# A change to a kernel

A Trainium2 kernel in raw Bass. Each change is traced through the code before it is run; then its result is given, and at the end why.

## The inputs

From the reference program:

~~~python
kernel_name = 'mk_dlrm_tower_d1_rec_r8_18cb6b'
~~~

The reference program's inputs, by name, type and shape:

~~~text
dense_ctx: float32 [2048, 16]
ids: int32 [2048, 32]
tbl_0: float32 [125000, 16]
tbl_1: float32 [12500, 16]
tbl_2: float32 [1000, 16]
tbl_3: float32 [1000, 16]
tbl_4: float32 [12500, 16]
tbl_5: float32 [1250, 16]
tbl_6: float32 [125000, 16]
tbl_7: float32 [12500, 16]
tbl_8: float32 [1000, 16]
tbl_9: float32 [1250, 16]
tbl_10: float32 [1250, 16]
tbl_11: float32 [1000, 16]
tbl_12: float32 [1250, 16]
tbl_13: float32 [1250, 16]
tbl_14: float32 [1250, 16]
tbl_15: float32 [125000, 16]
tbl_16: float32 [1000, 16]
tbl_17: float32 [125000, 16]
tbl_18: float32 [1250, 16]
tbl_19: float32 [12500, 16]
tbl_20: float32 [12500, 16]
tbl_21: float32 [1000, 16]
tbl_22: float32 [1000, 16]
tbl_23: float32 [12500, 16]
tbl_24: float32 [125000, 16]
tbl_25: float32 [12500, 16]
tbl_26: float32 [1250, 16]
tbl_27: float32 [1250, 16]
tbl_28: float32 [1000, 16]
tbl_29: float32 [125000, 16]
tbl_30: float32 [1000, 16]
tbl_31: float32 [12500, 16]
W_top1: float32 [208, 512]
b_top1: float32 [512]
W_top2: float32 [512, 256]
b_top2: float32 [256]
W_top3: float32 [256, 1]
L0_rec_W0: float32 [32, 32, 64]
L0_rec_W1: float32 [32, 64, 64]
L0_rec_W2: float32 [32, 64, 64]
~~~

## The kernel

This version passes the check below.

~~~python
from contextlib import ExitStack
import concourse.bass as bass
import numpy as np
from concourse import mybir
FP32 = mybir.dt.float32
BF16 = mybir.dt.bfloat16
I32 = mybir.dt.int32
U32 = mybir.dt.uint32
ACT = mybir.ActivationFunctionType
ALU = mybir.AluOpType
AXIS = mybir.AxisListType
B, M, D, K = 2048, 32, 16, 64
NB = 128
BT = B // NB
BLK = 512
BLOCKS = B * D // BLK
PAIRS = BLOCKS // 2
H1, H2, ND = 512, 256, 16
ST = 5
GT = 4
UNITS = BLOCKS * GT
OFF = 6
LAST = UNITS + OFF
KEPT = 10
PARTS = [(1, 32, 96), (0, 0, 32), (0, 96, 128)]
BUFS = {1: 3, 2: 2}
MADE = GT
EARLY = 24
WARM = 16
TURN_AT = {1: (1, 3), 2: (3, 0), 4: (0, 0)}
SUMS_AT = {1: [(2, 1), (4, 0), (4, 3), (5, 1), (5, 3)], 2: [(3, 2), (4, 0), (4, 2), (5, 0), (5, 2)]}
L0_AT = {1: [(4, 1), (4, 3), (5, 1), (5, 3), (6, 1)], 2: [(4, 1), (4, 3), (5, 1), (5, 3), (6, 1)]}
X1_AT = {1: (6, 2), 2: (6, 2)}
for later in range(3, PAIRS):
    TURN_AT.setdefault(later, (-1, 1))
    SUMS_AT[later] = [(0, 2) if later == 4 else (0, 0), (1, 1), (2, 2), (4, 0), (4, 3)]
    L0_AT[later] = [(3, 0), (3, 2), (4, 2), (5, 0), (5, 2)]
    X1_AT[later] = (6, 0)
def places(table):
    at = {}
    for p, where in table.items():
        for t, (o, i) in enumerate(where if isinstance(where, list) else [where]):
            at[8 * (p - 1) + o, i] = (p, t)
    return at
TURNS, SUMS, L0S, X1S = (places(table) for table in (TURN_AT, SUMS_AT, L0_AT, X1_AT))
SPLIT_AT = {1: (9, 10), 2: (4, 5)}
for later in range(3, BT):
    SPLIT_AT[later] = (1, 4)
PIECES = 9
GROUPS = [(2 * g, 2) for g in range(7)] + [(14, 1), (15, 1)]
LAST_GROUP = len(GROUPS) - 1
WIDEST = 2 * NB
def pieces_at():
    at = {}
    for g, (first, tiles) in enumerate(GROUPS[:-1]):
        ready = 16 * (first + tiles - 1) + 31
        for q in range(PIECES):
            if g < LAST_GROUP - 2:
                at[ready + (4 * q if q < 8 else 30), 2] = (g, q)
            elif g == LAST_GROUP - 2:
                at[ready + q, 2] = (g, q)
            else:
                at[ready - 5 + q, 2] = (g, q)
    return at
PIECES_AT = pieces_at()
HALF = BLK // 2
def x2_at():
    at = {}
    for s in range(BLOCKS):
        at[(4 * s + OFF - 2, 3) if s % 2 == 0 and s >= 4 else (4 * s + OFF - 1, 0)] = s
    return at
X2S = x2_at()
def halved(layer, s):
    return (layer, s) in ((1, 0), (2, BLOCKS - 1))
def tower(nc, dense_t, ids, tables, w_top1, b_top1, w_top2, b_top2, w_top3, w0_pairs, w0_all, w1, w2,
          sel_sums, identity, x0_rows, out):
    with ExitStack() as ctx:
        def sb(name, shape, dt=FP32):
            return ctx.enter_context(nc.sbuf_tensor(name, shape, dt))
        def pb(name, shape):
            return ctx.enter_context(nc.psum_tensor(name, shape, FP32))
        def sem(name):
            return ctx.enter_context(nc.semaphore(name))
        ident_b = sb("ident_b", [128, 128], BF16)
        sums = sb("sums", [128, ST, 128], BF16)
        u = sb("u", [128, ST + 1, K])
        wk = {1: sb("w1s", [128, 16, K]), 2: sb("w2s", [128, 16, K])}
        wt_a = sb("wt_a", [128, H1])
        wt_b = sb("wt_b", [K + ND + 1, H1])
        wt2 = sb("wt2", [128, H1 // 128, H2])
        wt3 = sb("wt3", [128, H2 // 128])
        bt2 = sb("bt2", [128, H2 // 128])
        idx = sb("idx", [128, BT, M], I32)
        emb = [sb(f"emb{i}", [128, M, D]) for i in range(2)]
        parts = sb("parts", [128, D, 4, M], BF16)
        rest = sb("rest", [128, D, M])
        x0 = [sb(f"x0_{i}", [128, 2, BLK], BF16) for i in range(2)]
        sq = [sb(f"sq{i}", [128, 2, BLK]) for i in range(2)]
        prod = {l: sb(f"prod{l}", [128, BUFS[l], GT, BLK]) for l in (1, 2)}
        kept = sb("kept", [128, KEPT, GT, BLK])
        zin = sb("zin", [128, 6, BLK])
        x3f = sb("x3f", [128, 4, BLK])
        x3 = x3f[0:K, :, :]
        fields = [x3f[96:128, 2 * i:2 * i + 2, :] for i in range(2)]
        z12 = sb("z12", [128, 2, WIDEST])
        z3d = sb("z3d", [K + ND + 1, 2, WIDEST])
        h1 = sb("h1", [128, H1 // 128, WIDEST])
        h2 = sb("h2", [128, H2 // 128, WIDEST])
        y = sb("y", [128, BT])
        y_last = sb("y_last", [1, NB])
        rows = MADE * GT
        flat = prod[1][:, :, :, :].rearrange("p a b n -> p (a b n)")
        pairs_in = flat[:, 0:2 * (ST + 1) * K].rearrange("p (a t k) -> p a t k", a=2, t=ST + 1)
        at = 2 * (ST + 1) * K
        all_in = flat[0:M, at:at + 2 * M * K].rearrange("p (m k) -> p m k", k=K)
        at += 2 * M * K
        wsum = flat[0:M, at:at + K]
        at += K
        ident = flat[:, at:at + 128]
        flat = prod[2][:, :, :, :].rearrange("p a b n -> p (a b n)")
        sums_raw = flat[:, 0:ST * 128].rearrange("p (t c) -> p t c", c=128)
        twice = flat[:, ST * 128:ST * 128 + (ST + 1) * K].rearrange("p (t k) -> p t k", k=K)
        pick = flat[:, 1024:1024 + rows * 64].bitcast(BF16).rearrange("p (b c) -> p b c", c=128)
        xp1 = pb("xp1", [128, BLK])
        accs = pb("accs", [128, 2, BLK])
        acc0 = pb("acc0", [128, BLK])
        wide = pb("wide", [128, 2, BLK])
        xe = pb("xe", [128, 2, BLK])
        xp = {1: xp1[:, :], 2: xe[:, 0, :]}
        exch = xe[:, 1, :]
        s_ids0 = sem("ids_first_loaded")
        s_ids = sem("ids_loaded")
        s_const = sem("consts_loaded")
        s_w0 = sem("w0_loaded")
        s_w12 = sem("w12_loaded")
        s_wtop = sem("wtop_loaded")
        s_early = sem("early_fields_gathered")
        s_gather = [sem(f"gathered{i}") for i in range(2)]
        s_sel = sem("selectors_ready")
        s_dense = [sem(f"dense_loaded{i}") for i in range(2)]
        s_wadd = sem("w0_added")
        s_u = sem("u_ready")
        s_pick = sem("row_selectors_ready")
        s_zero = sem("fourth_place_zero")
        s_high0 = sem("first_high_ready")
        s_rest0 = sem("first_rest_ready")
        s_mid0 = sem("first_middle_ready")
        s_low0 = sem("first_low_ready")
        s_turn0 = sem("first_turned")
        s_x0a = sem("first_block_turned_copied")
        s_x0b = sem("second_block_turned_copied")
        s_sum0 = sem("first_sums_ready")
        s_sq0 = sem("first_squares_ready")
        s_made = sem("row_made")
        s_madea = sem("row_kept_by_act")
        s_madeb = sem("row_kept_by_dve")
        s_high = sem("high_ready")
        s_rest = sem("rest_ready")
        s_mid = sem("middle_ready")
        s_low = sem("low_ready")
        s_wide = sem("wide_ready")
        s_took = sem("wide_taken")
        s_fields0 = sem("first_fields_copied")
        s_l0 = sem("l0_tile_done")
        s_fields = sem("fields_copied")
        s_stored = [sem(f"fields_stored{i}") for i in range(2)]
        s_kept = [sem(f"rows_kept{i}") for i in range(KEPT)]
        s_prod = {1: sem("prod1_ready"), 2: sem("prod2_ready")}
        s_done = {1: sem("unit1_done"), 2: sem("unit2_done")}
        s_x = {1: sem("x1_ready"), 2: sem("x2_ready")}
        s_xz = {1: sem("x1_taken"), 2: sem("x2_taken"), 3: sem("x3_taken")}
        s_zp = sem("z12_pair_added")
        s_zt = sem("z12_folding")
        s_z12 = sem("z12_ready")
        s_z3p = sem("z3_pair_added")
        s_z3t = sem("z3_folding")
        s_z3 = sem("z3_ready")
        s_z3l = sem("z3_last_folding")
        s_ev = sem("event_ready")
        s_taken = sem("event_taken")
        s_out = sem("out_stored")
        sum_banks = [wide, xe, accs, xe, accs]
        row_banks = [wide[:, 0, :], wide[:, 1, :], xe[:, 0, :], xe[:, 1, :], accs[:, 1, :]]
        by_dve = (1, 3)
        early, late = slice(0, EARLY), slice(EARLY, M)
        first_splits = [(slice(0, D), early), (slice(0, D // 2), late), (slice(D // 2, D), late)]
        def act_rows(b):
            return b - sum(r < b for r in by_dve)
        block = ctx.enter_context(nc.Block())
        @block.sync
        def _(sp):
            sp.dma_start(idx[:, 0, :], ids[0:NB, :]).then_inc(s_ids0, 16)
            sp.dma_start(ident, identity).then_inc(s_const, 16)
            sp.dma_start(sums_raw, sel_sums).then_inc(s_const, 16)
            sp.dma_start(idx[:, 1:BT, :], ids[NB:B, :].rearrange("(t p) f -> p t f", p=NB)).then_inc(s_ids, 16)
            for l, w in ((1, w1), (2, w2)):
                for lo, r in ((0, 0), (32, 1), (64, 1), (96, 0)):
                    sp.dma_start(wk[l][lo:lo + 32, :, :],
                                 w.rearrange("(r t) h k -> r h t k", r=2)[r, lo % 64:lo % 64 + 32])\
                        .then_inc(s_w12, 16)
            sp.dma_start(wt_a[:, :], w_top1[0:2 * K, :]).then_inc(s_wtop, 16)
            sp.dma_start(wt_b[0:K + ND, :], w_top1[2 * K:3 * K + ND, :]).then_inc(s_wtop, 16)
            sp.dma_start(wt_b[K + ND:K + ND + 1, :], b_top1.rearrange("(a n) -> a n", a=1)).then_inc(s_wtop, 16)
            sp.dma_start(wt2[:, :, :], w_top2.rearrange("(k p) n -> p k n", p=128)).then_inc(s_wtop, 16)
            sp.dma_start(wt3[:, :], w_top3.rearrange("(k p) n -> p (k n)", p=128),
                         allow_slow_non_contiguous=True).then_inc(s_wtop, 16)
            sp.dma_start(bt2[:, :], b_top2.rearrange("(k p) -> p k", p=128),
                         allow_slow_non_contiguous=True).then_inc(s_wtop, 16)
            def keep_rows(n):
                s, g = n // 4, n % 4
                if n >= KEPT:
                    sp.wait_ge(s_prod[2], n - KEPT + 1)
                for r, lo, hi in PARTS:
                    row = 16 * r + GT * g
                    sp.dma_start(
                        kept[lo:hi, n % KEPT, :, :].rearrange("p a n -> p (a n)"),
                        x0_rows[s // 2, s % 2:s % 2 + 1, row:row + GT, :].rearrange("j m n -> j (m n)")
                        .to_broadcast([hi - lo, GT * BLK])).then_inc(s_kept[n % KEPT], 16)
            def store_y(g):
                first, tiles = GROUPS[g]
                if g < LAST_GROUP:
                    sp.wait_ge(s_taken, 7 * g + 7)
                    sp.dma_start(out.rearrange("(t p) one -> p (t one)", p=NB)[:, first:first + tiles],
                                 y[:, first:first + tiles], allow_slow_non_contiguous=True).then_inc(s_out, 16)
                else:
                    sp.wait_ge(s_taken, 7 * g + 4)
                    sp.dma_start(out.rearrange("b one -> one b")[:, first * NB:B], y_last[:, :]).then_inc(s_out, 16)
            sp.wait_ge(s_fields0, 1)
            sp.dma_start(x0_rows[0].rearrange("j m n -> m j n"), fields[0]).then_inc(s_stored[0], 16)
            for n in range(MADE, UNITS):
                if n % 8 == 0 or n == MADE:
                    p = n // 8
                    sp.wait_ge(s_stored[p % 2], 16 * (p // 2 + 1))
                keep_rows(n)
            for g in range(len(GROUPS)):
                store_y(g)
            sp.wait_ge(s_out, 16 * len(GROUPS))
        @block.gpsimd
        def _(pool):
            def gather(t, lo, hi):
                if lo == 0 and t == 2:
                    pool.wait_ge(s_high0, len(first_splits))
                    pool.wait_ge(s_rest0, len(first_splits))
                elif lo == 0 and t > 2:
                    pool.wait_ge(s_high, t - 2)
                    pool.wait_ge(s_rest, t - 2)
                for m in range(lo, hi):
                    pool.indirect_dma_start(
                        emb[t % 2][:, m, :], None, tables[m],
                        bass.IndirectOffsetOnAxis(ap=idx[:, t, m:m + 1].bitcast(U32), axis=0)
                    ).then_inc(s_early if t == 0 and m < EARLY else s_gather[t % 2], 16)
            def split_rest(t):
                pool.wait_ge(s_high, t)
                pool.tensor_tensor(rest[:, :, :], emb[t % 2][:, :, :].rearrange("p m d -> p d m"),
                                   parts[:, :, 0, :], ALU.subtract).then_inc(s_rest, 1)
            def split_low(t):
                pool.wait_ge(s_mid, t)
                pool.tensor_tensor(parts[:, :, 2, :], rest[:, :, :], parts[:, :, 1, :],
                                   ALU.subtract).then_inc(s_low, 1)
            def z12_pair(pair):
                a = 2 * (pair % 3)
                pool.wait_ge(s_xz[1], 2 * pair + 2)
                pool.wait_ge(s_xz[2], 2 * pair + 2)
                pool.tensor_tensor(zin[:, a, :], zin[:, a, :], zin[:, a + 1, :], ALU.add).then_inc(s_zp, 1)
            def z12_fold(t):
                a, b = 2 * (2 * t % 3), 2 * ((2 * t + 1) % 3)
                pool.wait_ge(s_zp, 2 * t + 2)
                pool.tensor_tensor(zin[:, a, :], zin[:, a, :], zin[:, b, :], ALU.add).then_inc(s_zt, 1)
                pool.wait_ge(s_zt, 2 * t + 1)
                pool.tensor_tensor(zin[:, a, 0:2 * NB], zin[:, a, 0:2 * NB], zin[:, a, 2 * NB:4 * NB],
                                   ALU.add).then_inc(s_zt, 1)
                pool.wait_ge(s_zt, 2 * t + 2)
                g = [i for i, (first, tiles) in enumerate(GROUPS) if first <= t < first + tiles][0]
                c = (t - GROUPS[g][0]) * NB
                if g >= 2:
                    pool.wait_ge(s_ev, 7 * (g - 2) + 4)
                pool.tensor_tensor(z12[:, g % 2, c:c + NB], zin[:, a, 0:NB], zin[:, a, NB:2 * NB],
                                   ALU.add).then_inc(s_z12, 1)
            def z3_pair(pair):
                a = 2 * (pair % 2)
                pool.wait_ge(s_xz[3], 2 * pair + 2)
                pool.tensor_tensor(x3[:, a, :], x3[:, a, :], x3[:, a + 1, :], ALU.add).then_inc(s_z3p, 1)
            def z3_last_but_one():
                pool.wait_ge(s_z3p, PAIRS - 1)
                pool.wait_ge(s_xz[3], BLOCKS - 1)
                pool.tensor_tensor(x3[:, 0, :], x3[:, 0, :], x3[:, 2, :], ALU.add).then_inc(s_z3t, 1)
                pool.wait_ge(s_z3t, 2 * BT - 1)
                pool.tensor_tensor(x3[:, 0, 0:2 * NB], x3[:, 0, 0:2 * NB], x3[:, 0, 2 * NB:4 * NB],
                                   ALU.add).then_inc(s_z3t, 1)
                pool.wait_ge(s_z3t, 2 * BT)
                pool.tensor_tensor(x3[:, 0, 0:NB], x3[:, 0, 0:NB], x3[:, 0, NB:2 * NB], ALU.add).then_inc(s_z3t, 1)
            def z3_fold(t):
                pool.wait_ge(s_z3p, 2 * t + 2)
                pool.tensor_tensor(x3[:, 0, :], x3[:, 0, :], x3[:, 2, :], ALU.add).then_inc(s_z3t, 1)
                pool.wait_ge(s_z3t, 2 * t + 1)
                pool.tensor_tensor(x3[:, 0, 0:2 * NB], x3[:, 0, 0:2 * NB], x3[:, 0, 2 * NB:4 * NB],
                                   ALU.add).then_inc(s_z3t, 1)
                pool.wait_ge(s_z3t, 2 * t + 2)
                g = [i for i, (first, tiles) in enumerate(GROUPS) if first <= t < first + tiles][0]
                c = (t - GROUPS[g][0]) * NB
                if g >= 2:
                    pool.wait_ge(s_ev, 7 * (g - 2) + 4)
                pool.tensor_tensor(z3d[0:K, g % 2, c:c + NB], x3[:, 0, 0:NB], x3[:, 0, NB:2 * NB],
                                   ALU.add).then_inc(s_z3, 1)
            pool.wait_ge(s_ids0, 16)
            gather(0, 0, M)
            pool.wait_ge(s_ids, 16)
            for k, (ready, count) in enumerate(((s_turn0, 2), (s_x[1], 1), (s_prod[1], 4), (s_prod[1], 6))):
                pool.wait_ge(ready, count)
                gather(1, k * M // 4, (k + 1) * M // 4)
            split_rest(1)
            split_low(1)
            done = 0
            for n in range(10, LAST):
                t = n // 16 + 1
                if 2 <= t < BT and n % 16 == SPLIT_AT[t][0] + 1:
                    split_rest(t)
                if 2 <= t < BT and n % 16 == SPLIT_AT[t][1] + 1:
                    split_low(t)
                due = min(13 * (n - 9) // 4, M + 5 * (n - 19) // 2, M + 2 * (n - 5), M * (BT - 2))
                due = max(due, done)
                if due > done:
                    pool.wait_ge(s_prod[1], n)
                for k in range(done, due):
                    gather(2 + k // M, k % M, k % M + 1)
                done = due
                if n % 8 == 2:
                    z12_pair(n // 8 - 1)
                if n % 16 == 2 and n >= 18:
                    z12_fold(n // 16 - 1)
                if n % 8 == 7 and n >= 15 and n // 8 - 1 < PAIRS - 1:
                    z3_pair(n // 8 - 1)
                if n % 16 == 7 and n >= 23 and n // 16 - 1 < BT - 1:
                    z3_fold(n // 16 - 1)
            z3_last_but_one()
        @block.scalar
        def _(act):
            act.dma_start(pairs_in, w0_pairs).then_inc(s_w0, 16)
            act.dma_start(all_in, w0_all).then_inc(s_w0, 16)
            def load_dense(g):
                first, tiles = GROUPS[g]
                if g >= 2:
                    act.wait_ge(s_ev, 7 * (g - 2) + 4)
                act.dma_start(z3d[K:K + ND + 1, g % 2, 0:tiles * NB],
                              dense_t[:, first * NB:(first + tiles) * NB]).then_inc(s_dense[g % 2], 16)
            def split_first_high(k):
                d, m = first_splits[k]
                if k == 0:
                    act.wait_ge(s_early, 16 * EARLY)
                elif k == 1:
                    act.wait_ge(s_gather[0], 16 * (M - EARLY))
                nc.scalar.copy(parts[:, d, 0, m], emb[0][:, m, d].rearrange("p m d -> p d m")).then_inc(s_high0, 1)
            def split_first_mid(k):
                d, m = first_splits[k]
                act.wait_ge(s_rest0, k + 1)
                nc.scalar.copy(parts[:, d, 1, m], rest[:, d, m]).then_inc(s_mid0, 1)
            def first_square(t):
                if t >= 2:
                    act.wait_ge(s_l0, t - 1)
                act.wait_ge(s_sum0, t + 1)
                n = 2 if t < ST - 1 else 1
                nc.scalar.activation(sq[t % 2][:, 0:n, :], sum_banks[t][:, 0:n, :], ACT.Square).then_inc(s_sq0, 1)
            def keep_made(b):
                act.wait_ge(s_made, b + 1)
                nc.scalar.copy(kept[:, b // GT, b % GT, :], row_banks[b % len(row_banks)]).then_inc(s_madea, 1)
            def split_high(t):
                tile0 = M - EARLY if t % 2 == 0 else M
                act.wait_ge(s_gather[t % 2], 16 * (tile0 + M * (t // 2)))
                nc.scalar.copy(parts[:, :, 0, :], emb[t % 2][:, :, :].rearrange("p m d -> p d m"))\
                    .then_inc(s_high, 1)
            def split_mid(t):
                act.wait_ge(s_rest, t)
                nc.scalar.copy(parts[:, :, 1, :], rest[:, :, :]).then_inc(s_mid, 1)
            def take_x0(p):
                act.wait_ge(s_wide, 6 * (p - 1) + 1)
                nc.scalar.copy(x0[p % 2][:, :, :], wide[:, :, :]).then_inc(s_took, 1)
            def square(p, t):
                k = ST * p + t
                if k >= 2:
                    act.wait_ge(s_l0, k - 1)
                act.wait_ge(s_wide, 6 * (p - 1) + 2 + t)
                if t == 0:
                    if p >= 2:
                        act.wait_ge(s_stored[p % 2], 16 * (p // 2))
                    nc.scalar.copy(fields[p % 2], wide[0:M, :, :]).then_inc(s_fields, 1)
                n = 2 if t < ST - 1 else 1
                nc.scalar.activation(sq[k % 2][:, 0:n, :], wide[:, 0:n, :], ACT.Square).then_inc(s_took, 1)
                if t == 0:
                    act.wait_ge(s_fields, p)
                    act.dma_start(x0_rows[p].rearrange("j m n -> m j n"), fields[p % 2])\
                        .then_inc(s_stored[p % 2], 16)
            def take_x1(s):
                j = s % 2
                act.wait_ge(s_l0, ST * (s // 2 + 1))
                if s:
                    act.wait_ge(s_prod[1], 4 * s)
                src = acc0[64 * j:64 * j + 64, :]
                nc.scalar.activation(xp[1][0:64, :], src, ACT.Relu)
                nc.scalar.activation(xp[1][64:128, :], src, ACT.Relu).then_inc(s_x[1], 1)
                if s == 0:
                    for b in range(GT, rows):
                        keep_made(b)
                if s >= 6:
                    act.wait_ge(s_z12, (s - 6) // 4 + 1)
                nc.scalar.activation(zin[0:64, s % 6, :], src, ACT.Relu).then_inc(s_xz[1], 1)
            def take_x2(s):
                act.wait_ge(s_done[1], 4 * s + 4)
                if s:
                    act.wait_ge(s_prod[2], 4 * s)
                if halved(1, s):
                    src = [(accs[64 * c:64 * c + 64, s % 2, 0:HALF], slice(HALF * c, HALF * c + HALF))
                           for c in range(2)]
                else:
                    src = [(accs[0:64, s % 2, :], slice(0, BLK))]
                for half in range(2):
                    for bank, cols in src:
                        last = nc.scalar.activation(xp[2][64 * half:64 * half + 64, cols], bank, ACT.Relu)
                last.then_inc(s_x[2], 1)
                if s >= 6:
                    act.wait_ge(s_z12, (s - 6) // 4 + 1)
                for bank, cols in src:
                    last = nc.scalar.activation(zin[64:128, s % 6, cols], bank, ACT.Relu)
                last.then_inc(s_xz[2], 1)
            def take_x3(s):
                act.wait_ge(s_done[2], 4 * s + 4)
                if s >= 4:
                    act.wait_ge(s_z3, s // 4)
                if halved(2, s):
                    for c in range(2):
                        last = nc.scalar.activation(x3[:, s % 4, HALF * c:HALF * c + HALF],
                                                    accs[64 * c:64 * c + 64, s % 2, 0:HALF], ACT.Relu)
                else:
                    last = nc.scalar.activation(x3[:, s % 4, :], accs[64:128, s % 2, :], ACT.Relu)
                last.then_inc(s_xz[3], 1)
            def take_event(g, e):
                first, tiles = GROUPS[g]
                n = tiles * NB
                act.wait_ge(s_ev, 7 * g + e + 1)
                if e < 4:
                    nc.scalar.activation(h1[:, e, 0:n], exch[:, 0:n], ACT.Relu).then_inc(s_taken, 1)
                elif e < 6:
                    nc.scalar.activation(h2[:, e - 4, 0:n], exch[:, 0:n], ACT.Relu,
                                         bias=bt2[:, e - 4:e - 3]).then_inc(s_taken, 1)
                else:
                    nc.scalar.copy(y[:, first:first + tiles], exch[:, 0:tiles]).then_inc(s_taken, 1)
                if e == 3 and g + 2 < len(GROUPS):
                    load_dense(g + 2)
            def take_last(e):
                act.wait_ge(s_ev, 7 * LAST_GROUP + e + 1)
                if e == 0:
                    nc.scalar.activation(h1[:, :, 0:NB], exch[:, :].rearrange("p (c n) -> p c n", n=NB),
                                         ACT.Relu).then_inc(s_taken, 1)
                elif e < 3:
                    nc.scalar.activation(h2[:, e - 1, 0:NB], wide[:, e - 1, 0:NB], ACT.Relu,
                                         bias=bt2[:, e - 1:e]).then_inc(s_taken, 1)
                else:
                    nc.scalar.copy(y_last[:, :], exch[0:1, 0:NB]).then_inc(s_taken, 1)
            load_dense(0)
            load_dense(1)
            split_first_high(0)
            split_first_mid(0)
            split_first_high(1)
            split_first_high(2)
            split_first_mid(1)
            split_first_mid(2)
            act.wait_ge(s_turn0, 1)
            nc.scalar.copy(x0[0][:, 0, :], wide[:, 0, :]).then_inc(s_x0a, 1)
            for t in range(ST):
                first_square(t)
            for b in range(GT):
                if b not in by_dve:
                    keep_made(b)
            take_x1(0)
            act.wait_ge(s_wtop, 16 * 6)
            for n in range(LAST):
                for i in range(GT):
                    t = n // 16 + 1
                    if i == 1 and t < BT and n % 16 == SPLIT_AT[t][0]:
                        split_high(t)
                    if i == 1 and t < BT and n % 16 == SPLIT_AT[t][1]:
                        split_mid(t)
                    if (n, i) in X2S:
                        take_x2(X2S[n, i])
                    if n % 4 == (OFF + 4) % 4 and i == 0 and n >= OFF + 4:
                        take_x3((n - OFF - 4) // 4)
                    if (n, i) in TURNS:
                        take_x0(TURNS[n, i][0])
                    if (n, i) in SUMS:
                        square(*SUMS[n, i])
                    if n % 8 == 2 and i == 0 and n + 2 < UNITS:
                        take_x1((n + 2) // 4)
                    if (n, i) in X1S:
                        take_x1(2 * X1S[n, i][0])
                    if (n, i) in PIECES_AT:
                        g, q = PIECES_AT[n, i]
                        if q < 4 or q == 8:
                            take_event(g, min(q, 6))
                        elif q % 2:
                            take_event(g, 4 + (q - 4) // 2)
            take_x3(BLOCKS - 1)
            for e in range(4):
                take_last(e)
        @block.vector
        def _(dve):
            dve.wait_ge(s_const, 16 * 2)
            nc.vector.tensor_copy(sums[:, :, :], sums_raw).then_inc(s_sel, 1)
            nc.vector.tensor_copy(ident_b[:, :], ident).then_inc(s_sel, 1)
            dve.wait_ge(s_sel, 1)
            for c in range(2):
                field = sums[:, ST - 1, M + 16 * c:M + 16 * c + 2 * rows].rearrange("p (a b) -> p b a", a=2)
                nc.vector.tensor_copy(pick[:, :, 64 * c:64 * c + 64].rearrange("p b (a q) -> p b a q", a=2),
                                      field.unsqueeze(3).to_broadcast([128, rows, 2, 32])).then_inc(s_pick, 1)
            nc.vector.memset(parts[:, :, 3, :], 0.0).then_inc(s_zero, 1)
            dve.wait_ge(s_w0, 16 * 2)
            nc.vector.tensor_tensor(twice, pairs_in[:, 0, :, :], pairs_in[:, 1, :, :], ALU.add)\
                .then_inc(s_wadd, 1)
            nc.vector.tensor_reduce(wsum, all_in.rearrange("p m k -> p k m"), AXIS.X, ALU.add).then_inc(s_wadd, 1)
            dve.wait_ge(s_wadd, 2)
            nc.vector.tensor_scalar(u[:, :, :], twice, 0.5, None, ALU.mult).then_inc(s_wadd, 1)
            dve.wait_ge(s_wadd, 3)
            nc.vector.scalar_tensor_tensor(u[0:M, 0, :], wsum, -0.5, twice[0:M, 0, :], ALU.mult, ALU.add)\
                .then_inc(s_u, 1)
            def split_first_rest(k):
                d, m = first_splits[k]
                dve.wait_ge(s_high0, k + 1)
                nc.vector.tensor_tensor(rest[:, d, m], emb[0][:, m, d].rearrange("p m d -> p d m"),
                                        parts[:, d, 0, m], ALU.subtract).then_inc(s_rest0, 1)
            def split_first_low(k):
                d, m = first_splits[k]
                dve.wait_ge(s_mid0, k + 1)
                nc.vector.tensor_tensor(parts[:, d, 2, m], rest[:, d, m], parts[:, d, 1, m],
                                        ALU.subtract).then_inc(s_low0, 1)
            def keep_made(b):
                dve.wait_ge(s_made, b + 1)
                nc.vector.tensor_copy(kept[:, b // GT, b % GT, :], row_banks[b % len(row_banks)])\
                    .then_inc(s_madeb, 1)
            def z3_last():
                dve.wait_ge(s_xz[3], BLOCKS)
                nc.vector.tensor_tensor(x3[:, 3, 0:2 * NB], x3[:, 3, 0:2 * NB], x3[:, 3, 2 * NB:4 * NB],
                                        ALU.add).then_inc(s_z3l, 1)
                dve.wait_ge(s_z3l, 1)
                nc.vector.tensor_tensor(x3[:, 3, 0:NB], x3[:, 3, 0:NB], x3[:, 3, NB:2 * NB],
                                        ALU.add).then_inc(s_z3l, 1)
                dve.wait_ge(s_z3l, 2)
                dve.wait_ge(s_z3t, 2 * BT + 1)
                g = LAST_GROUP
                dve.wait_ge(s_ev, 7 * (g - 2) + 4)
                dve.wait_ge(s_z3, BT - 1)
                nc.vector.tensor_tensor(z3d[0:K, g % 2, 0:NB], x3[:, 3, 0:NB], x3[:, 0, 0:NB],
                                        ALU.add).then_inc(s_z3, 1)
            def products(layer, q):
                if q % 4 == 0:
                    dve.wait_ge(s_x[layer], q // 4 + 1)
                if layer == 1:
                    if q < MADE:
                        dve.wait_ge(s_madea, act_rows(GT * (q + 1)))
                        dve.wait_ge(s_madeb, len(by_dve))
                    else:
                        loads = q // KEPT + (q % KEPT >= MADE)
                        dve.wait_ge(s_kept[q % KEPT], 48 * loads)
                if q >= BUFS[layer]:
                    dve.wait_ge(s_done[layer], q - BUFS[layer] + 1)
                nc.vector.tensor_tensor(prod[layer][:, q % BUFS[layer], :, :], kept[:, q % KEPT, :, :],
                                        xp[layer][:, :].unsqueeze(1).to_broadcast([128, GT, BLK]),
                                        ALU.mult).then_inc(s_prod[layer], 1)
            split_first_rest(0)
            split_first_low(0)
            split_first_rest(1)
            split_first_rest(2)
            split_first_low(1)
            split_first_low(2)
            dve.wait_ge(s_turn0, 2)
            nc.vector.tensor_copy(x0[0][:, 1, :], wide[:, 1, :]).then_inc(s_x0b, 1)
            dve.wait_ge(s_sq0, 1)
            nc.vector.tensor_copy(fields[0], wide[0:M, :, :]).then_inc(s_fields0, 1)
            for b in by_dve:
                keep_made(b)
            for n in range(LAST):
                if n < UNITS:
                    products(1, n)
                if n >= OFF:
                    products(2, n - OFF)
            z3_last()
        @block.tensor
        def _(pe):
            mm = nc.tensor.matmul
            def turn_block(p, j):
                for i in range(4):
                    d = 8 * (p % 2) + 2 * i + j
                    last = mm(wide[:, j, i * NB:(i + 1) * NB], parts[:, d, :, :].rearrange("p a m -> p (a m)"),
                              ident_b[:, :], start=True, stop=True)
                return last
            def turn(p):
                if p == 1:
                    pe.wait_ge(s_low0, 3)
                    pe.wait_ge(s_madea, act_rows(rows))
                else:
                    pe.wait_ge(s_low, p // 2)
                    pe.wait_ge(s_took, 6 * (p - 1))
                turn_block(p, 0)
                turn_block(p, 1).then_inc(s_wide, 1)
            def sum_block(p, t, j, bank):
                for c in range(2):
                    last = mm(bank[64 * c:64 * c + 64, :], sums[:, t, 64 * c:64 * c + 64], x0[p % 2][:, j, :],
                              start=True, stop=True)
                return last
            def sum_last(p, bank):
                for j in range(2):
                    last = mm(bank[64 * j:64 * j + 64, :], sums[:, ST - 1, 0:64], x0[p % 2][:, j, :],
                              start=True, stop=True)
                return last
            def sum_fields(p, t):
                pe.wait_ge(s_took, 6 * (p - 1) + 1 + t)
                if t < ST - 1:
                    sum_block(p, t, 0, wide[:, 0, :])
                    last = sum_block(p, t, 1, wide[:, 1, :])
                else:
                    last = sum_last(p, wide[:, 0, :])
                last.then_inc(s_wide, 1)
            def l0_tile(p, t):
                k = ST * p + t
                if p == 0:
                    pe.wait_ge(s_sq0, t + 1)
                else:
                    pe.wait_ge(s_took, 6 * (p - 1) + 2 + t)
                if t == 0 and p:
                    pe.wait_ge(s_xz[1], 2 * p)
                for j in range(2):
                    w, squares = (u[:, t, :], sq[k % 2][:, j, :]) if t < ST - 1 else \
                        (u[:, t + j, :], sq[k % 2][:, 0, :])
                    last = mm(acc0[64 * j:64 * j + 64, :], w, squares, start=t == 0, stop=t == ST - 1)
                last.then_inc(s_l0, 1)
            def first_sums(t):
                if t == 0:
                    pe.wait_ge(s_x0a, 1)
                elif t >= 3:
                    pe.wait_ge(s_sq0, t - 1)
                if t < ST - 1:
                    sum_block(0, t, 0, sum_banks[t][:, 0, :])
                    if t == 0:
                        pe.wait_ge(s_x0b, 1)
                    last = sum_block(0, t, 1, sum_banks[t][:, 1, :])
                else:
                    last = sum_last(0, sum_banks[t][:, 0, :])
                last.then_inc(s_sum0, 1)
            def make_row(b):
                r = b - len(row_banks)
                if r >= 0 and r in by_dve:
                    pe.wait_ge(s_madeb, by_dve.index(r) + 1)
                elif r >= 0:
                    pe.wait_ge(s_madea, act_rows(r + 1))
                bank = row_banks[b % len(row_banks)]
                for c in range(2):
                    last = mm(bank[64 * c:64 * c + 64, :], pick[:, b, 64 * c:64 * c + 64], x0[0][:, 0, :],
                              start=True, stop=True)
                last.then_inc(s_made, 1)
            def contract(layer, q, i):
                t = GT * (q % 4) + i
                s = q // 4
                if i == 0:
                    pe.wait_ge(s_prod[layer], q + 1)
                if t == 0 and s >= 2:
                    pe.wait_ge(s_xz[layer + 1], s - 1)
                if t == 0 and (layer, s) in ((2, 0), (2, BLOCKS - 1)):
                    pe.wait_ge(s_xz[2], s + 1)
                if halved(layer, s):
                    for c in range(2):
                        last = mm(accs[64 * c:64 * c + 64, s % 2, 0:HALF], wk[layer][:, t, :],
                                  prod[layer][:, q % BUFS[layer], i, HALF * c:HALF * c + HALF],
                                  start=t == 0, stop=t == 15)
                else:
                    last = mm(accs[64 * (layer - 1):64 * layer, s % 2, :], wk[layer][:, t, :],
                              prod[layer][:, q % BUFS[layer], i, :], start=t == 0, stop=t == 15)
                if i == GT - 1:
                    last.then_inc(s_done[layer], 1)
            def h1_rows(g, q, at):
                n = GROUPS[g][1] * NB
                for src, w in ((z12[:, g % 2, 0:n], wt_a), (z3d[:, g % 2, 0:n], wt_b)):
                    for c in range(2):
                        col = 128 * q + 64 * c
                        last = mm(exch[64 * c:64 * c + 64, at:at + n], w[:, col:col + 64], src,
                                  start=w is wt_a, stop=w is wt_b)
                return last
            def h2_rows(g, j, bank, steps):
                n = GROUPS[g][1] * NB
                for k in steps:
                    for c in range(2):
                        col = 128 * j + 64 * c
                        last = mm(bank[64 * c:64 * c + 64, 0:n], wt2[:, k, col:col + 64], h1[:, k, 0:n],
                                  start=k == 0, stop=k == 3)
                return last
            def y_rows(g):
                for t in range(GROUPS[g][1]):
                    for k in range(2):
                        for c in range(2):
                            b = t * NB + 64 * c
                            last = mm(exch[64 * c:64 * c + 64, t:t + 1], h2[:, k, b:b + 64],
                                      wt3[:, k:k + 1], start=k == 0, stop=k == 1)
                return last
            def sums_ready(g):
                first, tiles = GROUPS[g]
                pe.wait_ge(s_dense[g % 2], 16 * (g // 2 + 1))
                pe.wait_ge(s_z12, first + tiles)
                pe.wait_ge(s_z3, first + tiles)
            def piece(g, q):
                if q < 4 or q % 2 == 0:
                    e = 7 * g + (q if q < 4 else q // 2 + 2)
                    if e:
                        pe.wait_ge(s_taken, e)
                if q == 0:
                    sums_ready(g)
                if q < 4:
                    h1_rows(g, q, 0).then_inc(s_ev, 1)
                elif q < 8:
                    last = h2_rows(g, (q - 4) // 2, exch, (0, 1) if q % 2 == 0 else (2, 3))
                    if q % 2:
                        last.then_inc(s_ev, 1)
                else:
                    y_rows(g).then_inc(s_ev, 1)
            pe.wait_ge(s_sel, 2)
            pe.wait_ge(s_pick, 2)
            pe.wait_ge(s_zero, 1)
            pe.wait_ge(s_u, 1)
            pe.wait_ge(s_early, 16 * EARLY)
            for k in range(WARM):
                if k == WARM - 2:
                    pe.wait_ge(s_low0, 2)
                    for j in range(2):
                        turn_block(0, j).then_inc(s_turn0, 1)
                mm(acc0[:, 0:(ST + 1) * K], u[:, 0:2, :].rearrange("p t k -> p (t k)"),
                   u[:, :, :].rearrange("p t k -> p (t k)"), start=True, stop=True)
            for t in range(3):
                first_sums(t)
            l0_tile(0, 0)
            first_sums(3)
            l0_tile(0, 1)
            first_sums(4)
            l0_tile(0, 2)
            pe.wait_ge(s_fields0, 1)
            pe.wait_ge(s_sq0, 4)
            for b in range(GT):
                make_row(b)
            l0_tile(0, 3)
            l0_tile(0, 4)
            for b in range(GT, 9):
                make_row(b)
            pe.wait_ge(s_w12, 16 * 8)
            pe.wait_ge(s_wtop, 16 * 6)
            for n in range(LAST):
                if n == 0:
                    for b in range(9, 12):
                        make_row(b)
                elif n == 1:
                    for b in range(12, rows):
                        make_row(b)
                for i in range(GT):
                    if n < UNITS:
                        contract(1, n, i)
                    if n >= OFF:
                        contract(2, n - OFF, i)
                    if (n, i) in TURNS:
                        turn(TURNS[n, i][0])
                    if (n, i) in SUMS:
                        sum_fields(*SUMS[n, i])
                    if (n, i) in L0S:
                        l0_tile(*L0S[n, i])
                    if (n, i) in PIECES_AT:
                        piece(*PIECES_AT[n, i])
            g = LAST_GROUP
            pe.wait_ge(s_taken, 7 * g)
            sums_ready(g)
            for q in range(4):
                last = h1_rows(g, q, q * NB)
            last.then_inc(s_ev, 1)
            pe.wait_ge(s_taken, 7 * g + 1)
            for j in range(2):
                h2_rows(g, j, wide[:, j, :], range(4)).then_inc(s_ev, 1)
            pe.wait_ge(s_taken, 7 * g + 3)
            for k in range(2):
                last = mm(exch[0:1, 0:NB], wt3[:, k:k + 1], h2[:, k, 0:NB], start=k == 0, stop=k == 1)
            last.then_inc(s_ev, 1)
def kernel(**inputs):
    import numpy as _np
    import concourse.bacc as _bacc
    from concourse import mybir as _mybir
    from concourse.bass_utils import run_bass_kernel_spmd as _run
    nc = _bacc.Bacc("TRN2", target_bir_lowering=False, num_devices=1)
    arrays = {}
    def dram(name, a):
        a = _np.ascontiguousarray(a)
        arrays[f"in_{name}"] = a
        return nc.dram_tensor(f"in_{name}", a.shape, _mybir.dt.from_np(a.dtype), kind="ExternalInput").ap()
    args = {n: dram(n, inputs[n]) for n in inputs if n not in ("dense_ctx", "L0_rec_W0")}
    p = _np.arange(128)[:, None, None]
    t = _np.arange(ST)[None, :, None]
    q = _np.arange(128)[None, None, :]
    shift = _np.where(4 * t + q // M <= M // 2, 4 * t + q // M, 0)
    sel_sums = (((p % M == q % M) | (p % M == (q % M + shift) % M)) & (p < 3 * M)).astype(_np.float32)
    w0 = _np.asarray(inputs["L0_rec_W0"])
    w0_pairs = _np.zeros((128, 2, ST + 1, K), _np.float32)
    for s in range(M // 2 + 1):
        for a in range(M):
            for row, tile in ((s % 4 * M + a, s // 4), (64 + a, ST))[:1 + (s // 4 == ST - 1)]:
                w0_pairs[row, 0, tile] = w0[a, (a + s) % M]
                if s < M // 2:
                    w0_pairs[row, 1, tile] = w0[(a + s) % M, a]
    w0_all = _np.concatenate([w0, w0.transpose(1, 0, 2)], axis=1)
    dense_t = _np.concatenate([_np.asarray(inputs["dense_ctx"]).T, _np.ones((1, B), _np.float32)])
    x0_rows = nc.dram_tensor("x0_rows", (PAIRS, 2, M, BLK), FP32, kind="Internal").ap()
    out = nc.dram_tensor("out_0", (B, 1), FP32, kind="ExternalOutput").ap()
    tower(nc, dram("dense_t", dense_t), args["ids"], [args[f"tbl_{f}"] for f in range(M)],
          args["W_top1"], args["b_top1"], args["W_top2"], args["b_top2"], args["W_top3"],
          dram("w0_pairs", w0_pairs), dram("w0_all", w0_all), args["L0_rec_W1"], args["L0_rec_W2"],
          dram("sel_sums", sel_sums),
          dram("identity", _np.eye(128, dtype=_np.float32)), x0_rows, out)
    r = _run(nc, [arrays], core_ids=[0])
    return r.results[0]["out_0"]
~~~

## The check

Each version is built for the chip and then run in the instruction-level simulator with its race detector on. The run must end, and the outputs must be finite and agree with the reference within bounds. A version can fail by a data race, a semaphore race, a deadlock, NaN or inf, wrong values, a read of memory that it has not written, or a refusal by the build. The simulator fills memory that was never written with NaN and refuses most reads of bytes that still belong to an earlier tile.

## Change 1, to the kernel above

~~~diff
--- before.py
+++ after.py
@@ -606,8 +606,9 @@
                 return last
             def sum_last(p, bank):
                 for j in range(2):
-                    last = mm(bank[64 * j:64 * j + 64, :], sums[:, ST - 1, 0:64], x0[p % 2][:, j, :],
-                              start=True, stop=True)
+                    for h in range(2):
+                        last = mm(bank[64 * h:64 * h + 64, HALF * j:HALF * j + HALF], sums[:, ST - 1, 0:64],
+                                  x0[p % 2][:, j, HALF * h:HALF * h + HALF], start=True, stop=True)
                 return last
             def sum_fields(p, t):
                 pe.wait_ge(s_took, 6 * (p - 1) + 1 + t)
@@ -625,10 +626,16 @@
                     pe.wait_ge(s_took, 6 * (p - 1) + 2 + t)
                 if t == 0 and p:
                     pe.wait_ge(s_xz[1], 2 * p)
-                for j in range(2):
-                    w, squares = (u[:, t, :], sq[k % 2][:, j, :]) if t < ST - 1 else \
-                        (u[:, t + j, :], sq[k % 2][:, 0, :])
-                    last = mm(acc0[64 * j:64 * j + 64, :], w, squares, start=t == 0, stop=t == ST - 1)
+                if t < ST - 1:
+                    for j in range(2):
+                        last = mm(acc0[64 * j:64 * j + 64, :], u[:, t, :], sq[k % 2][:, j, :],
+                                  start=t == 0, stop=False)
+                else:
+                    for j in range(2):
+                        for h in range(2):
+                            rows_h, cols = slice(64 * h, 64 * h + 64), slice(HALF * h, HALF * h + HALF)
+                            last = mm(acc0[64 * j:64 * j + 64, cols], u[rows_h, t + h, :],
+                                      sq[k % 2][rows_h, 0, HALF * j:HALF * j + HALF], start=False, stop=True)
                 last.then_inc(s_l0, 1)
             def first_sums(t):
                 if t == 0:
~~~

### Trace

1. Hunk by hunk. Hunk 1, `sum_last`: two matmuls with 512 columns become four with 256. The output `bank[64*j.., :]` becomes `bank[64*h.., HALF*j..]`, and `x0[p % 2][:, j, :]` is read in column halves; the banks are `wide[:, 0, :]` (p>=1) and `accs[:, 0, :]` (p=0). Hunk 2, `l0_tile`: for t<4 the two matmuls keep their operands, with `stop=False`. For t=4 two matmuls with contraction 128 become four with contraction 64, using `u[rows_h, t + h, :]` and `sq[k % 2][rows_h, 0, HALF*j..]`, into `acc0[64*j.., cols]`. No semaphore, buffer or wait changes.

2. Does the new layout of the fifth sums agree between writer and reader? Writer: j=0,h=0 puts block 0, columns 0:256, on partitions 0:64, columns 0:256. j=0,h=1 puts block 0, columns 256:512, on partitions 64:128, columns 0:256. j=1,h=0 and j=1,h=1 put block 1 at columns 256:512 on the two partition halves. The four outputs cover 128 x 512 without overlap. The square copies `[:, 0:1, :]` unchanged into `sq[k % 2][:, 0, :]`. Reader j=1,h=1 takes partitions 64:128, columns 256:512, which is block 1's second half, and writes `acc0[64:128, 256:512]`, that same block and half. The layouts agree.

3. Are the weights right for 64 rows? `w0_pairs` for s=16 fills rows a (0..31) of tile 4 and rows 64+a of tile 5. With h=0 the slice is `u[0:64, 4, :]`, rows 0..31 nonzero; with h=1 it is `u[64:128, 5, :]`, local rows 0..31 nonzero. The sums columns 0:31 use shift 16 and 32:63 shift 0; the latter meet zero weights, which come from `_np.zeros` through `twice`, so they are written. Index t+h is at most 5, and `u` has ST+1=6 tiles. Numerically the same result.

4. Do the accumulation flags survive? In `sum_last` each matmul starts and stops. The j=1,h=0 start clears the bits of the bank in quadrants 0 and 1, but not the data of columns 0:256, and nothing accumulates there later. In `l0_tile`, t=0 starts on all 512 columns of both partition halves, setting every bit; t=1..3 add; t=4 has `start=False` and each of its four outputs meets set bits, so it adds. The final tile covers all four (j, column half) regions once. Values hold if the writes land.

5. Are waits intact? t=4 still waits `s_sq0 >= 5` for p=0, or `s_took >= 6*(p-1)+6` for p>=1 (6 for p=1, 18 for p=3). `last.then_inc(s_l0, 1)` sits on the fourth matmul, and the Trainium skill on the TensorEngine states that matmuls start and complete in program order, so one increment stands for four. `s_l0` still grows by 5 per pair, and `take_x1` waits `ST * (s // 2 + 1)`: 5, 5, 10. `sum_last` still yields one increment of `s_wide` or `s_sum0`. No cross-engine order is lost.

6. Operand legality: lhsT and rhs both begin at partition 0 or 64, output at 0 or 64, sizes 64 by 64. The row position follows the operands' start partition and the column position the output's, so the tile positions are (0,0), (64,0), (0,64), (64,64). Legal. fp32 with fp32, 256 columns, within one 2 KiB bank.

7. The new fact is the row positions. Which matmuls in the passing code start a 64-row operand at partition 64? `contract`, `sum_block`, `make_row`, `h1_rows`, `h2_rows`, `y_rows` and the warm-up all contract from partition 0 over 128 rows (81 for `wt_b`); their splits are column tiles at output partitions 0 and 64. So row tiles appear for the first time here. The `sum_last` hunk keeps all 128 rows with column tiles in disjoint partitions, which may share a bank.

8. May two row tiles of the final l0 tile touch one bank at once? By hand, p=0, t=4: instruction 1 is j=0,h=0, row tile 0, writing `acc0[0:64, 0:256]`. Instruction 2 is j=0,h=1, row tile 64, writing `acc0[0:64, 256:512]`. `acc0` is `[128, BLK]` in fp32, 512 x 4 = 2048 bytes, one bank; both write quadrants 0 and 1 of it. Disjoint columns are no help, since a collision goes by bank and quadrant. Instructions 3 and 4 do likewise on quadrants 2 and 3.

9. Does anything order instruction 1's writes before instruction 2's? Between them stand no wait, no semaphore increment and no other instruction. Queue order states starts and ends, but matmuls on distinct row groups run concurrently with starts about 4 ns apart, while each streams 256 columns. The Trainium skill on PSUM says different row tiles may not access the same bank at the same time, that software must synchronise them, and that two TensorE writes from different row tiles of one tiling mode into one bank and quadrant raise the collision error. Step 5's completion order protects the later reader only. The suspicion stands.

10. Does it recur? p=0 is followed by the same pair of instructions for p=1 up to the last, at each `L0_AT[p][4]`. The neighbours `contract(1, ...)` are full-row matmuls into `accs`, another bank, and lie outside the four-matmul run.

11. Weighing: layout, weights, flags, semaphores and shapes close. What remains is an unordered pair of row-tile writes into `acc0`'s single bank, met first in `l0_tile(0, 4)`, before the main loop, on every schedule since the two are adjacent on one queue. The forecast is a PSUM bank conflict; the remaining doubt is whether the detector reports two matmuls of one queue, because the values alone would agree.

Verdict before the run: it fails with a data race (chance of passing: 30 in 100).

### Result

The version failed with a data race.

~~~text
PsumBankConflict: PSUM bank conflict (core 0): PE WRITE(acc0) and the earlier PE WRITE(acc0) both use PSUM bank 3, partitions 0-31, and nothing orders them: the earlier instruction is PE instruction #61 and engine PE is only synchronized with PE instructions through #50. PSUM collision: two Tensor Engine matmuls from different row tiles (stationary operands at SBUF partitions 0 and 64, tiling mode 64x64) write the same PSUM bank quadrant (partitions 0-63 and 0-63) without ordering. The PE array runs different row tiles of one tiling mode concurrently; on trn2 this is NRT error 1004 (PSUM_COLLISION) at 4 or more fp32 columns per matmul and silently wrong sums at 1-2 columns.
Prior Instruction I-6717 :  PE Matmult wait:S[first_squares_ready]>=5 out=[dt.float32@acc0_set:[[512, 64], [1, 256]]] in=[dt.float32@sq0_set:[[1024, 64], [1, 256]], dt.float32@u_set+256:[[384, 64], [1, 64]]] start_tensor_calc=False stop_tensor_calc=True tile_size=(64, 64) tile_position=(0, 0) 
Current Instruction I-6718 :  PE Matmult out=[dt.float32@acc0_set+256:[[512, 64], [1, 256]]] in=[dt.float32@sq0_set+65536:[[1024, 64], [1, 256]], dt.float32@u_set+24896:[[384, 64], [1, 64]]] start_tensor_calc=False stop_tensor_calc=True tile_size=(64, 64) tile_position=(64, 0) 
~~~

## Trying a fix

Steps 8 and 9 found this fault: #61 is the `j=0,h=0` matmul and I-6718 `j=0,h=1`, at stationary partitions 0 and 64, both writing `acc0` in bank 3. One completion wait between the row tiles supplies the order and keeps both new layouts.

~~~diff
--- before.py
+++ after.py
@@ -163,4 +163,5 @@
         s_fields0 = sem("first_fields_copied")
         s_l0 = sem("l0_tile_done")
+        s_l0h = sem("l0_low_rows_done")
         s_fields = sem("fields_copied")
         s_stored = [sem(f"fields_stored{i}") for i in range(2)]
@@ -632,9 +633,12 @@
                                   start=t == 0, stop=False)
                 else:
-                    for j in range(2):
-                        for h in range(2):
-                            rows_h, cols = slice(64 * h, 64 * h + 64), slice(HALF * h, HALF * h + HALF)
+                    for h in range(2):
+                        rows_h, cols = slice(64 * h, 64 * h + 64), slice(HALF * h, HALF * h + HALF)
+                        for j in range(2):
                             last = mm(acc0[64 * j:64 * j + 64, cols], u[rows_h, t + h, :],
                                       sq[k % 2][rows_h, 0, HALF * j:HALF * j + HALF], start=False, stop=True)
+                        if h == 0:
+                            last.then_inc(s_l0h, 1)
+                            pe.wait_ge(s_l0h, p + 1)
                 last.then_inc(s_l0, 1)
             def first_sums(t):
~~~

Both row-tile-0 matmuls now complete before either at row 64 starts, in every pair. Pairs run in increasing p, each adding one to `s_l0h`, so `p + 1` is reached by a matmul already queued and cannot deadlock. The last matmul still raises `s_l0`. Operands and sums are unchanged. One semaphore is added. The remaining risk is a fault hidden behind the first, such as the split stop flags or the new `sum_last` regions. Chance of passing: 90 in 100.

The patched version stopped with an error in the simulator.

~~~text
RuntimeError: I-6720: start=False matmul into acc0 outside an open accumulation group in that PSUM bank (none started, already stopped, or the data belongs to another group): missing start=True?
~~~

### A second try, on top of the first

The run no longer reports the bank conflict. The first fault is gone, and a second that it hid now shows. I-6720 is a `start=False` matmul into `acc0` outside an open group. In `l0_tile`, t=0 starts one group per block over 512 columns; t=1 to 3 keep it open. At t=4 each block receives two matmuls, one per column half. The `h=0` one already carries `stop=True`, so `h=1`, for the same partitions and bank, finds the group stopped. I-6720 is likely that `j=0,h=1` matmul. Change 1 set this off by putting `stop=True` on all four. The repair here is to stop each block's group at its last matmul only, `h == 1`. A new `start=True` there would open a different group. The new `sum_last` matmuls all start their own groups and need no change.

~~~diff
--- before.py
+++ after.py
@@ -637,5 +637,5 @@
                         for j in range(2):
                             last = mm(acc0[64 * j:64 * j + 64, cols], u[rows_h, t + h, :],
-                                      sq[k % 2][rows_h, 0, HALF * j:HALF * j + HALF], start=False, stop=True)
+                                      sq[k % 2][rows_h, 0, HALF * j:HALF * j + HALF], start=False, stop=h == 1)
                         if h == 0:
                             last.then_inc(s_l0h, 1)
~~~

Each block's group now runs from t=0 through its `h=1` matmul and stops once. Blocks 0 and 1 lie on separate quadrants, as in the passing kernel, so stopping block 0 leaves block 1 open. The wait on `s_l0h` still separates the row tiles. The remaining risk is a simulator that tracks stops by column, which would leave the first 256 columns open when they are read; the error on disjoint columns speaks against it. Chance of passing: 86 in 100.

The patched version passed the check.

The pass bears out both causes: the completion wait orders the row tiles, and the later stop keeps each block's group open. It cures the fault; the patched version was not run on a chip. The one wait also orders pairs on separate quadrants, as `j=0,h=0` before `j=1,h=1`, and gives up overlap between row tiles. Both layouts of the change stay. No run tested the `sum_last` hunk alone; the code shows no other place to mend.

## Why change 1 failed

Two rules decide the case. By the Trainium skill on PSUM, writes from different row tiles of one tiling mode to one bank and quadrant need an order; disjoint columns do not supply it. Before the change each of these matmuls contracted over 128 rows from partition 0, so there was a single row tile, and the two blocks were column tiles on disjoint partitions, which may share a bank.

The second rule is the simulator's: in this kernel a `start=False` matmul needs a group still open in that bank on its block's quadrants, and a `stop=True` on half of the columns already closes it for that block. Before the change each block had one matmul at t=4, so its stop came last.

The row-tile fault would harm a chip: the PSUM page measured error 1004 for such writes at 4 or more columns, and here there are 256 (this kernel on a chip: not run). The early stop is different: the same page measured no observable effect of `last_mm` on hardware. So the second try, taken alone, meets only the simulator's rule; the wait of the first try is what removes the fault that a chip would meet.

The trace in hindsight. Steps 7 to 9 decided the first failure. Step 10 lists only `contract(1, ...)` as a neighbour; at `L0_AT[1][4]`, (6, 1), `contract(2, 0, 1)` comes directly before, also full-row and into `accs`, so its conclusion stands. The first result settles the doubt of step 11: the detector does report two matmuls of one engine. Step 4 followed the starts and the set bits but did not ask where each group stops, and that was the second failure. Step 11 was therefore wrong to count the flags among what closes, and wrong that only the pair of row tiles remained: under the simulator's rule the early stop remained too. The agreement of the values in steps 2 to 4 was run to an end only in the patched version, which passed with the same layout and weights; the recurrence at later pairs was never shown as a failure, since the first pair stopped the run.

To carry over. When a change splits the contraction of matmuls by partition, so that operands start at partitions 0 and 64, check whether the resulting row tiles write the same PSUM bank and quadrant with nothing ordering them; disjoint columns and one issuing queue do not make that safe. When it also splits the last matmul of an accumulation group, check that the stop stays on the last piece for those partitions.
